# A change to a kernel

A Trainium2 kernel in raw Bass. Each change is traced through the code before it is run; then its result is given, and at the end why.

## The inputs

From the reference program:

~~~python
kernel_name = 'mk_seq_preln_d2_jaxref_r8_461a20'
~~~

The reference program's inputs, by name, type and shape:

~~~text
L0_attn_resid_pre: float32 [2, 1024, 256]
L0_attn_Wq: float32 [2048, 256]
L0_attn_Wk: float32 [2048, 256]
L0_attn_Wv: float32 [2048, 256]
L0_attn_Wo: float32 [256, 2048]
L0_ffn_w_gate_up: float32 [2048, 256]
L0_ffn_w_proj: float32 [256, 1024]
L1_attn_in_proj_weight: float32 [1024, 256]
L1_attn_conv1d_weight: float32 [512, 4]
L1_attn_x_proj_weight: float32 [160, 512]
L1_attn_dt_proj_weight: float32 [512, 128]
L1_attn_dt_proj_bias: float32 [512]
L1_attn_A_log: float32 [512, 16]
L1_attn_D: float32 [512]
L1_attn_out_proj_weight: float32 [256, 512]
L1_ffn_w_gate: float32 [256, 1024]
L1_ffn_w_up: float32 [256, 1024]
L1_ffn_w_down: float32 [1024, 256]
~~~

## The kernel

This version passes the check below. Parts that the changes do not touch are left out, as marked.

~~~python
import math
from contextlib import ExitStack
import numpy as np
import concourse.bass as bass
from concourse import mybir
F32 = mybir.dt.float32
F32R = mybir.dt.float32r
BF16 = mybir.dt.bfloat16
ACT = mybir.ActivationFunctionType
ALU = mybir.AluOpType
AX_X = mybir.AxisListType.X
P = 128
BANK = 512
B, S, D = 2, 1024, 256
KD = D // P
TILES = S // P
H, DH = 16, 128
PAIRS = H // 2
LAST_PAIR = B * PAIRS - 1
F = 4 * D
KF = F // P
GROUP = 64
DI, DN, DR, DC = 512, 16, 128, 4
DT = DI // P
RING = 4
# ... lines 26 to 34 left out
def program(nc, x_in, slopes_in, wqk_in, wv_in, wo_in, wgu0_in, wp0_in, win_in, wx_in, wdt_in,
            wout_in, vec_in, alog_in, wgu1_in, wdn1_in, out):
    ctx = ExitStack()
    with ctx:
        def sem(name):
            return ctx.enter_context(nc.semaphore(name))
        def dram(name, shape, dt):
            return nc.dram_tensor(name, shape, dt).ap()
        def place(stack, name, shape, dt=F32):
            return stack.enter_context(nc.sbuf_tensor(name, shape, dt))
        x = place(ctx, "x", [P, B * TILES, D])
        ident = place(ctx, "ident", [P, P])
# ... lines 47 to 57 left out
        skip_d = vecs[:, DT * (DC + 1):DT * (DC + 2)]
        ps = ctx.enter_context(nc.psum_tensor("ps", [P, 8, BANK], F32))
        bc_dram = dram("bc_dram", (B * 2 * DN, S), F32)
        NQ = KD * 2 * F + KF * D
        NGU = KD * 2 * F
        Q_COLS = (NGU // PAIRS, (NQ - NGU) // PAIRS)
        Q_MAX = max(Q_COLS)
        LOW_BLOCKS, HIGH_BLOCKS = 10, 26
        PLACES = 3
        mem = ExitStack()
# ... lines 68 to 110 left out
        def causal_row(k):
            u, qt = k // 8, k % 8
            at = qt * (qt + 1) // 2 + (HIGH_BLOCKS * u if qt >= 4 else 0)
# ... lines 114 to 119 left out
        sel_mem.close()
        late = ExitStack()
        diag_mem = ExitStack()
        m_dB1 = place(diag_mem, "m_dB1", [P, DN, P])
        diag_mem.close()
        win_hi = place(late, "win_hi", [P, KD, 2 * DI], F32R)
        win_lo = place(late, "win_lo", [P, KD, 2 * DI], F32R)
        wx_hi = place(late, "wx_hi", [P, DT, DR + 2 * DN], F32R)
# ... lines 128 to 135 stand in the diff
        m_xh1 = place(late, "m_xh1", [P, KD, S], F32R)
        m_xl1 = place(late, "m_xl1", [P, KD, S], F32R)
        raw_rest = place(late, "raw_rest", [P, NQ - 2 * KD * S])
        mem = ExitStack()
        gu_hi = place(mem, "gu_hi", [P, KD, 2 * F], F32R)
        gu_lo = place(mem, "gu_lo", [P, KD, 2 * F], F32R)
        dn_hi = place(mem, "dn_hi", [P, KF, D], F32R)
        dn_lo = place(mem, "dn_lo", [P, KF, D], F32R)
        f_mem = ExitStack()
        f_xn = place(f_mem, "f_xn", [P, 2, D])
        f_xh = place(f_mem, "f_xh", [P, 2, D], F32R)
# ... lines 147 to 159 left out
        g_xh = place(mem, "g_xh", [P, 2, KD, BANK], F32R)
        g_xl = place(mem, "g_xl", [P, 2, KD, BANK], F32R)
# ... lines 162 to 166 left out
        mem.close()
        mem = ExitStack()
        m_delta = place(mem, "m_delta", [P, DT, S])
        uy_mem = ExitStack()
        m_u = place(uy_mem, "m_u", [P, DT, S])
        m_y = place(uy_mem, "m_y", [P, DT, S])
        uy_mem.close()
        xc_hi = place(mem, "xc_hi", [P, DT, S], F32R)
        xc_lo = place(mem, "xc_lo", [P, DT, S], F32R)
        m_xc = place(mem, "m_xc", [P, DT, S])
# ... lines 177 to 187 stand in the diff
        m_xl0 = place(pre, "m_xl0", [P, KD, S], F32R)
        low_mem = ExitStack()
        m_xp = place(low_mem, "m_xp", [P, 2, DC - 1 + S])
        m_dl_h = place(low_mem, "m_dl_h", [P, S], F32R)
        m_dl_l = place(low_mem, "m_dl_l", [P, S], F32R)
        m_bc = place(low_mem, "m_bc", [2 * DN, S])
        low_mem.close()
        m_l = place(pre, "m_l", [P, DT, S])
        pre.close()
# ... lines 197 to 203 stand in the diff
        m_e = m_uT[:, :, :, :].rearrange("p h t c -> p (h t c)").rearrange("p (e n) -> p e n", n=S)
        m_xn1 = m_uT[:, 0, :, :]
        m_x = ((m_xh0, m_xl0), (m_xh1, m_xl1))
        m_dB = (raw_rest[:, :].rearrange("p (n q) -> p n q", q=P), m_dB1)
        m_zT = m_z[:, :, :].rearrange("p a n -> p (a n)").rearrange("p (h t c) -> p h t c", h=2, c=2 * P)
        m_yT = m_xc[:, :, :].rearrange("p a n -> p (a n)").rearrange("p (h t c) -> p h t c", h=2, c=2 * P)
        m_da = m_y
        m_uB = m_u[:, :, :].rearrange("p a n -> p (a n)").rearrange("p (r t c) -> p r t c", r=2, c=2 * P)
        m_xn = m_u[:, 0:2, :].rearrange("p a n -> p (a n)").rearrange("p (t d) -> p t d", d=D)
        ends = {e: sem(f"{e}_phases") for e in ("sp", "pe", "act", "dve", "pool")}
        seen = sem("seen")
        x_first, x_in_s, const_in = sem("x_first"), (sem("x_in0"), sem("x_in1")), sem("const_in")
# ... lines 216 to 236 left out
        (g_stat, g_mv, g_eps, g_rstd, g_xn_s, g_xt, g_xh_s, g_xl_s, g_gu, g_silu, g_hd, g_absd, g_step, g_sp, g_hh_s,
         g_hl_s, g_dn, g_res) = (
            sem(n) for n in (
                "g_stat", "g_mv", "g_eps", "g_rstd", "g_xn_ready", "g_xt_full", "g_xh_ready", "g_xl_ready",
                "g_gu_full", "g_silu", "g_h_done", "g_abs_done", "g_step", "g_sparse", "g_hh_ready", "g_hl_ready",
                "g_dn_full", "g_res"))
# ... lines 243 to 255 stand in the diff
        def phase_end(eng, me, number):
            eng.drain().then_inc(ends[me], 1)
            for other in ends:
                if other != me:
                    eng.wait_ge(ends[other], number)
        def passes(exact_weights=False):
            return ((0, 0), (1, 0)) if exact_weights else ((0, 0), (0, 1), (1, 0))
        def s_bank(n):
            return 2 * (n % 2)
        def unit(b, half, it, v, e):
            return it * (2 * RING) + ((2 * b + half) * HALF_UNITS + 2 * v + e)
        def pair(b, half, it, v):
            return it * RING + ((2 * b + half) * (HALF_UNITS // 2) + v)
        def y_block(t, e):
            return ps[:, t // 2, (t % 2) * 2 * P + e * P:(t % 2) * 2 * P + (e + 1) * P]
        def y_bank(b, e):
            if e < 2:
                return 4 + 2 * e
            return (6, 4)[e - 2] if b < B - 1 else (2, 0)[e - 2]
# ... lines 275 to 303 left out
        def _(sp):
# ... lines 305 to 360 left out
            at = 0
# ... lines 362 to 400 left out
        def pe_free(pe, p, pos, begin=False, last=False):
# ... lines 402 to 418 left out
        def pe_qk(pe, p, b, m, pos):
            pe.wait_ge(w_lo_s, p + 1)
            u, kind = m // 2, m % 2
            for c in range(2):
                bank = ps[:, s_bank(pos) + c, :]
                seq = [(a, w, k) for a, w in passes() for k in range(KD)]
# ... lines 425 to 429 left out
        def pe_qk_half(pe, m, c):
            u, kind = m // 2, m % 2
            seq = [(a, w, k) for a, w in passes() for k in range(KD)]
# ... lines 433 to 437 left out
        def pe_v(pe, p, b, m, bank):
            pe.wait_ge(wv_lo_s, p + 1)
            for t in range(4):
                tok = (4 * m + t) * P
                cols = ps[:, bank + t // 2, (t % 2) * 2 * DH:(t % 2 + 1) * 2 * DH]
                seq = [(a, w, k) for a, w in passes() for k in range(KD)]
# ... lines 444 to 474 left out
        def pe_transposes(pe, p, idx):
# ... lines 476 to 479 left out
            for r in range(r0, 4):
                at = causal_row(8 * u + 4 * g + r)[0] + j * P
# ... lines 482 to 498 left out
        def pe_out(pe, p, m, pos):
            pe.wait_ge(wo_lo_s, p + 1)
            pe.wait_ge(z_read, p * 4 + (3 + m + 2))
            for t in range(4):
                tok = (4 * m + t) * P
                cols = ps[:, s_bank(pos) + t // 2, (t % 2) * D:(t % 2 + 1) * D]
                seq = [(a, w, u) for u in range(2) for a, w in passes()]
# ... lines 506 to 606 left out
        def pe_ffn(pe, n_bodies):
# ... lines 608 to 614 left out
            def gate_up(p, j):
                pe.wait_ge(f_xt_lo, p + 1)
                for c in range(2):
                    s = 2 * j + c
                    pe.wait_ge(f_hd, p * 4 + (s + 1))
                    for half in range(2):
                        seq = [(a, w, k) for a, w in passes(True) for k in range(KD)]
# ... lines 622 to 636 left out
            def down(p, j):
                pe.wait_ge(f_ht_lo, p * 4 + (2 * j + 2 + 2))
                pe.wait_ge(f_res, p * 2 + (j + 2))
                seq = [(a, w, k) for a, w in passes(True) for k in range(KF)]
# ... lines 641 to 690 left out
        def pe_sparse(pe):
            def gate_up(u, e, part=0):
# ... lines 693 to 698 left out
                at = (2 * e + u % 2) * P
                for half in range(2):
                    seq = [(a, w, k) for a, w in passes() for k in range(KD)]
# ... lines 702 to 707 left out
            def down(u, t):
# ... lines 709 to 711 left out
                seq = [(e, a, w) for e in range(4) for a, w in passes()]
# ... lines 713 to 742 left out
        def pe_in_proj(pe, b, e, c, bank):
            hi, lo = m_x[b]
            seq = [(a, w, k) for a, w in passes() for k in range(KD)]
# ... lines 746 to 750 left out
        def pe_in_z(pe, b, t, bank):
            hi, lo = m_x[b]
            seq = [(a, w, k) for a, w in passes() for k in range(KD)]
# ... lines 754 to 765 left out
        def pe_mamba_pre(pe, b):
# ... lines 767 to 778 left out
            if b:
                pe.wait_ge(m_o_added, TILES // 2 * b)
# ... lines 781 to 811 left out
            for half in range(2):
# ... lines 813 to 817 left out
                for e in range(2):
                    pe.wait_ge(m_sp, 5 * DT * b + 3 * DT + 2 * (2 * half + e) + 2)
                    for t in range(TILES):
                        mm = nc.tensor.transpose(ps[:, 4 * half + t // 2, (t % 2) * 2 * P + e * P:
                                                    (t % 2) * 2 * P + (e + 1) * P],
# ... lines 823 to 832 stand in the diff
                                             m_uB[:, v % 2, t, e * P:(e + 1) * P], ident[:, :])
                t = TILES - 1
# ... lines 835 to 860 stand in the diff
                    expand(0, 0, v, e)
                    add_state(0, 0, v - 1, e)
            pe.wait_ge(diag_b, DIAG_POOL * (b + 1))
            pe.wait_ge(diag_b_rest, (DN - DIAG_POOL) * (b + 1))
            with pe.Fori(1, last + 1) as it:
                for v in range(RING):
                    for e in range(2):
                        expand(0, it, v, e)
                        if v:
                            add_state(0, it, v - 1, e)
                        else:
                            add_state(0, it - 1, RING - 1, e)
            for e in range(2):
                expand(1, 0, 0, e)
                add_state(0, last, RING - 1, e, end=True)
# ... lines 876 to 900 stand in the diff
                        expand(1, it, v, e)
                        if v:
                            add_state(1, it, v - 1, e)
                        else:
                            add_state(1, it - 1, RING - 1, e)
            for e in range(2):
# ... lines 907 to 929 stand in the diff
        def _(pe):
            pe.wait_ge(pool_const, 4)
            pe_attention(pe)
# ... lines 933 to 943 left out
            pe.wait_ge(scan_done, 4 + 2 * HALF_UNITS)
            pe_in_x(pe, 1, range(2))
            pe.wait_ge(yz_done, 3)
            pe_mamba_out(pe, 0, (0, 1), range(4))
            pe.wait_ge(yz_done, 4)
            pe_y_turn(pe, 0, 2)
# ... lines 950 to 959 stand in the diff
            pe_mamba_scan(pe, 1)
# ... lines 961 to 967 stand in the diff
            pe_sparse(pe)
        def act_norm(act, n, hi, bank0=0, halves=range(2)):
            for half in halves:
                for k in range(KD):
                    act.wait_ge(n_tp, 4 * n + 2 * half + k + 1)
                    nc.scalar.activation(hi[:, k, half * BANK:(half + 1) * BANK], ps[:, bank0 + 2 * half + k, :],
                                         ACT.Copy).then_inc(n_hi, 1)
        def act_attention(act):
            flat4, flat3 = "p a b c -> p (a b c)", "p a b -> p (a b)"
            def split_qk(p):
                act.wait_ge(w_in, p * 16 + 16)
                nc.scalar.activation(wqk_hi[:, :, :, :].rearrange(flat4), wqk_raw[:, :, :, :].rearrange(flat4),
                                     ACT.Copy).then_inc(w_hi_s, 1)
            def split_v(p):
                act.wait_ge(wv_in_s, p * 16 + 16)
                nc.scalar.activation(wv_hi[:, :, :].rearrange(flat3), wv_raw[:, :, :].rearrange(flat3),
                                     ACT.Copy).then_inc(w_hi_s, 1)
            def split_out(p):
                act.wait_ge(wo_in_s, p * 16 + 16)
                act.wait_ge(o_full, p * 2)
                nc.scalar.activation(wo_hi[:, :, :].rearrange(flat3), wo_raw[:, :, :].rearrange(flat3),
                                     ACT.Copy).then_inc(wo_hi_s, 1)
# ... lines 990 to 999 left out
            def v(p, m, pos):
                act.wait_ge(v_full, p * 2 + (m + 1))
                act.wait_ge(pv_done, p * 24 + (PLACES if m else PLACES - 4))
                nc.scalar.activation(v_hi[:, 4 * m:4 * m + 4, :].rearrange("p t n -> p (t n)"),
                                     ps[:, s_bank(pos):s_bank(pos) + 2, :].rearrange("p a n -> p (a n)"),
                                     ACT.Copy).then_inc(v_split, 1)
# ... lines 1006 to 1009 left out
            def copy(p, k, count, bank):
                at, n = causal_row(k)
# ... lines 1012 to 1014 left out
                nc.scalar.activation(prob[:, at:at + n], flat[:, o:o + n], ACT.Copy).then_inc(s_copied, 1)
            def exps(p, k, order=MASK_ROWS):
                at, n = causal_row(k)
# ... lines 1018 to 1020 left out
            def pts(p, idx):
# ... lines 1022 to 1024 left out
                nc.scalar.activation(turned(pt_hi, edge_hi, idx, r0), ps[:, 4 + idx % 2, r0 * P:BANK],
                                     ACT.Copy).then_inc(pt_split, 1)
            def z(p, u, g):
                act.wait_ge(pv_done, p * 24 + (HALF * u + (12 if g else 4) + PLACES))
                nc.scalar.activation(z_hi[:, u, g * BANK:(g + 1) * BANK], ps[:, 6 + g, :],
                                     ACT.Copy).then_inc(z_split, 1)
# ... lines 1031 to 1172 left out
        def act_ffn_weights(act, chunks):
            for i in chunks:
                whole, hi, _ = weight_chunks()[i]
                nc.scalar.activation(hi, whole, ACT.Copy).then_inc(fw_hi, 1)
# ... lines 1177 to 1231 left out
        def act_sparse_rows_hi(act, q):
            for k in range(KD):
                act.wait_ge(g_xt, 2 * q + k + 1)
                nc.scalar.activation(g_xh[:, q % 2, k, :], turned_rows(q, k), ACT.Copy).then_inc(g_xh_s, 1)
        def act_sparse(act):
# ... lines 1237 to 1250 left out
            def h_hi(u, c):
                toks = slice(c * BANK // 2, (c + 1) * BANK // 2)
                act.wait_ge(g_sp, 2 * u + c + 1)
                nc.scalar.activation(g_hh[:, u % 2, :, toks], g_h[:, u % 2, :, toks], ACT.Copy).then_inc(g_hh_s, 1)
# ... lines 1255 to 1281 left out
            for t in range(2, QUAD):
                act.wait_ge(g_sp, 2 * final + t)
                nc.scalar.activation(g_hh[:, final % 2, :, t * P:(t + 1) * P], g_h[:, final % 2, :, t * P:(t + 1) * P],
                                     ACT.Copy).then_inc(g_hh_s, 1)
        def mamba_weights():
# ... lines 1287 to 1293 stand in the diff
            return parts
        def act_mamba_weights(act):
# ... lines 1296 to 1301 stand in the diff
            if e >= 2:
                act.wait_ge(m_conv, DT * b + e - 1)
            for c in range(2):
                act.wait_ge(m_in_full, 16 * b + 2 * e + c + 1)
                bank = ps[:, in_bank(b, 2 * e + c), :]
                nc.scalar.activation(m_xp[:, e % 2, DC - 1 + c * BANK:DC - 1 + (c + 1) * BANK], bank,
                                     ACT.Copy).then_inc(m_in_read, 1)
                nc.scalar.activation(m_delta[:, e, c * BANK:(c + 1) * BANK], bank, ACT.Copy,
                                     scale=conv_w[:, e * DC + DC - 1:e * DC + DC]).then_inc(m_in_read, 1)
        def act_mamba_pre(act, b):
            for e in range(DT):
                act.wait_ge(m_conv, DT * b + e + 1)
                nc.scalar.activation(m_xc[:, e, :], m_delta[:, e, :], ACT.Silu).then_inc(m_silu, 1)
                act.wait_ge(m_silu, DT * b + e + 1)
                nc.scalar.activation(xc_hi[:, e, :], m_xc[:, e, :], ACT.Copy).then_inc(m_xc_hi, 1)
# ... lines 1317 to 1321 left out
            for c in range(2):
                act.wait_ge(m_xd_full, 4 * b + c + 1)
                nc.scalar.activation(m_dl_h[:, c * BANK:(c + 1) * BANK], ps[:, 2 * c, :],
                                     ACT.Copy).then_inc(m_xd_read, 1)
            for c in range(2):
                act.wait_ge(m_xd_full, 4 * b + 2 + c + 1)
                nc.scalar.activation(m_bc[:, c * BANK:(c + 1) * BANK], ps[0:2 * DN, 2 * c + 1, :],
                                     ACT.Copy).then_inc(m_xd_read, 1)
# ... lines 1330 to 1348 left out
            nc.scalar.activation(m_bT[:, :, :].rearrange("p t n -> p (t n)"), ps[:, 4, 0:2 * DN * TILES],
                                 ACT.Copy).then_inc(bt_read, 1)
            act.wait_ge(ut_full, 2 * b + 1)
            for c in range(2):
                nc.scalar.activation(m_uT[:, 0, 4 * c:4 * c + 4, :].rearrange("p t c -> p (t c)"),
                                     ps[:, 2 * c:2 * c + 2, :].rearrange("p a n -> p (a n)"),
                                     ACT.Copy).then_inc(ut0_read, 1)
# ... lines 1356 to 1358 left out
        def act_mamba_scan(act, b):
            last = DN // RING - 1
            def spread(half, it, v):
                act.wait_ge(db_done, unit(b, half, it, v, 0) + 2)
                for t in range(TILES - 1):
                    nc.scalar.activation(m_uB[:, v % 2, t, :], m_uT[:, half, t, :], ACT.Copy,
                                         scale=m_bT[:, t, bass.ds(it * RING + v, 1)]).then_inc(ub_done, 1)
            def decays(half, it, v):
                for e in range(2):
                    act.wait_ge(scan_done, unit(b, half, it, v, e) + 1)
                    nc.scalar.activation(m_da[:, 2 * (v % 2) + e, :], m_delta[:, 2 * half + e, :], ACT.Exp,
                                         scale=negA[:, bass.ds(it * (RING * DT) + (DT * v + 2 * half + e), 1)]
                                         ).then_inc(da_done, 1)
            def four(half, it, y0=False):
# ... lines 1373 to 1379 stand in the diff
            act.wait_ge(bt_read, b + 1)
            spread(0, 0, 0)
            act.wait_ge(ut_full, 2 * b + 2)
# ... lines 1383 to 1390 left out
            four(1, 1, y0=True)
            spread(1, 2, 0)
            with act.Fori(2, last) as it:
# ... lines 1394 to 1404 stand in the diff
        def act_quant(act):
            for n in range(0, 12, 2):
                act.wait_ge(q_tp, n + 1)
                nc.scalar.activation(quant_bank(n), ps[:, n % 4, :].bitcast(BF16)[:, 0:BANK],
                                     ACT.Copy).then_inc(q_ev_act, 1)
        @block.scalar
        def _(act):
# ... lines 1412 to 1419 left out
            act_in_x(act, 0, 0)
            act_in_x(act, 0, 1)
# ... lines 1422 to 1438 stand in the diff
            act_sparse(act)
        def dve_norm_stats(dve, n, b, tiles=range(TILES)):
            for t in tiles:
                nc.vector.bn_stats(stats[:, t, :], x[:, b * TILES + t, :]).then_inc(n_stat, 1)
            for t in tiles:
                dve.wait_ge(n_stat, TILES * n + t + 1)
                nc.vector.bn_aggr(mv[:, t, :], stats[:, t, :]).then_inc(n_mv, 1)
        def dve_norm_xn(dve, n, b, xn):
            dve.wait_ge(n_rstd, n + 1)
            for t in range(TILES):
                nc.vector.tensor_scalar(xn[:, t, :], x[:, b * TILES + t, :], mv[:, t, 0:1], rstd[:, t:t + 1],
                                        ALU.subtract, ALU.mult).then_inc(n_xn, 1)
        def dve_norm_lo(dve, n, lo, hi, bank0=0, halves=range(2)):
            for half in halves:
                for k in range(KD):
                    dve.wait_ge(n_hi, 4 * n + 2 * half + k + 1)
                    cols = slice(half * BANK, (half + 1) * BANK)
                    nc.vector.tensor_tensor(lo[:, k, cols], ps[:, bank0 + 2 * half + k, :],
                                            hi[:, k, cols].bitcast(F32), ALU.subtract).then_inc(n_lo, 1)
        def dve_attention(dve):
            def head_bias(p, b, u):
                dve.wait_ge(masked, p * 16 + (8 * u + 8 - 16))
                nc.vector.tensor_scalar(bias[:, u, :], ramp[:, :], slopes[:, bass.ds((p - PAIRS * b) * 2 + u, 1)],
                                        None, ALU.mult).then_inc(bias_ready, 1)
            def qk(p, m, pos):
                dve.wait_ge(hi_done, p * 4 + (m + 1))
                src = ps[:, s_bank(pos):s_bank(pos) + 2, :].rearrange("p a n -> p (a n)")
                if m % 2 == 0:
                    nc.vector.scalar_tensor_tensor(qk_lo[:, m, :], src, SCALE, qk_hi[:, m, :].bitcast(F32),
                                                   ALU.mult, ALU.subtract).then_inc(s_read, 1)
                else:
                    nc.vector.tensor_tensor(qk_lo[:, m, :], src, qk_hi[:, m, :].bitcast(F32),
                                            ALU.subtract).then_inc(s_read, 1)
# ... lines 1472 to 1481 left out
            def first_bias(u):
                nc.vector.tensor_scalar(bias[:, u, :], ramp[:, :], slopes[:, u:u + 1], None,
                                        ALU.mult).then_inc(bias_ready, 1)
            def first_xn(t):
                nc.vector.tensor_scalar(a_xn[:, t, :], x[:, t, :], mv[:, t, 0:1], rstd[:, t:t + 1],
                                        ALU.subtract, ALU.mult).then_inc(n_xn, 1)
            def mask(p, k, order=LOAD_ROWS):
                at, n = causal_row(k)
# ... lines 1490 to 1496 left out
            def pt_rest(p, idx):
                r0 = value_block(idx)[3]
                dve.wait_ge(pt_split, p * 24 + (idx + 1))
                nc.vector.tensor_tensor(turned(pt_lo, edge_lo, idx, r0), ps[:, 4 + idx % 2, r0 * P:BANK],
                                        turned(pt_hi, edge_hi, idx, r0).bitcast(F32),
                                        ALU.subtract).then_inc(pt_read, 1)
# ... lines 1503 to 1544 left out
            def q_parts(p, b):
# ... lines 1546 to 1580 left out
                def result():
                    after()
                    at = (p - PAIRS * b) * n + NGU * b
# ... lines 1584 to 1868 left out
        def dve_sparse(dve):
# ... lines 1870 to 1973 left out
            for t in range(2, QUAD):
                toks = slice(t * P, (t + 1) * P)
                dve.wait_ge(g_hh_s, 2 * final + t)
                nc.vector.tensor_tensor(g_hl[:, final % 2, :, toks], g_h[:, final % 2, :, toks],
                                        g_hh[:, final % 2, :, toks].bitcast(F32), ALU.subtract).then_inc(g_hl_s, 1)
            for i in range(2):
                residual(UNITS // 2 - 1, i)
        def dve_mamba_weights(dve):
            for n, (whole, hi, lo) in enumerate(mamba_weights()):
                dve.wait_ge(mw_hi, n + 1)
                nc.vector.tensor_tensor(lo, whole, hi.bitcast(F32), ALU.subtract).then_inc(mw_lo, 1)
# ... lines 1985 to 1988 left out
        def dve_mamba_pre(dve, b):
# ... lines 1990 to 1997 left out
            def xc_low(e):
                dve.wait_ge(m_xc_hi, DT * b + e + 1)
                nc.vector.tensor_tensor(xc_lo[:, e, :], m_xc[:, e, :], xc_hi[:, e, :].bitcast(F32),
                                        ALU.subtract).then_inc(m_xc_lo, 1)
# ... lines 2002 to 2017 left out
            for c in range(2):
                dve.wait_ge(m_xd_read, 4 * b + c + 1)
                cols = slice(c * BANK, (c + 1) * BANK)
                nc.vector.tensor_tensor(m_dl_l[:, cols], ps[:, 2 * c, :], m_dl_h[:, cols].bitcast(F32),
                                        ALU.subtract).then_inc(m_xd_lo, 1)
            dve.wait_ge(m_xd_full, 4 * (b + 1))
            k = 0
            def did(ins):
                nonlocal k
                ins.then_inc(m_sp, 1)
                k += 1
                dve.wait_ge(m_sp, 5 * DT * b + k)
            for e in range(DT):
                dve.wait_ge(m_dt_act, 4 * DT * b + 3 * e + 3)
                did(nc.vector.tensor_scalar(m_u[:, e, :], m_e[:, e, :], 1.0, -1.0, ALU.add, ALU.add))
                did(nc.vector.tensor_tensor(m_y[:, e, :], m_e[:, e, :], m_u[:, e, :], ALU.subtract))
# ... lines 2034 to 2044 left out
            for n in range(DIAG_POOL, DN):
                nc.vector.tensor_scalar(m_dB[b][:, n, :], ident[:, :], m_bT[:, TILES - 1, n:n + 1], None,
                                        ALU.mult).then_inc(diag_b_rest, 1)
        def dve_mamba_scan(dve, b):
            def state(half, it, v, es=range(2)):
                for e in es:
                    n = unit(b, half, it, v, e)
                    dve.wait_ge(da_done, n + 1)
                    dve.wait_ge(y_added, n + 5)
                    dve.wait_ge(db_done, n + 5)
                    nc.vector.tensor_tensor_scan(m_h[:, 2 * (v % 2) + e, :], m_da[:, 2 * (v % 2) + e, :], drive(e),
                                                 0.0, ALU.mult, ALU.add).then_inc(scan_done, 1)
            with dve.Fori(0, DN // RING) as it:
                for v in range(RING):
                    state(0, it, v)
            for v in range(RING):
                state(1, 0, v)
                if v == 0:
                    for c in range(2):
# ... lines 2064 to 2072 stand in the diff
                    dve_sparse_stats(dve, 0)
            with dve.Fori(3, DN // RING) as it:
                for v in range(RING):
                    state(1, it, v)
        def dve_mamba_gate(dve, b, half, c):
            dve.wait_ge(y_added, 8 + (2 * b + half + 1) * HALF_UNITS)
# ... lines 2079 to 2089 stand in the diff
                dve.wait_ge(fw_hi, i + 1)
                nc.vector.tensor_tensor(lo, whole, hi.bitcast(F32), ALU.subtract).then_inc(fw_lo, 1)
        def dve_mamba_post(dve, b):
            if b < B - 1:
                dve.wait_ge(hc_done, 2 * HALF_UNITS * (b + 1))
                dve_pad(dve)
            if b == B - 1:
                dve_mamba_end(dve)
# ... lines 2098 to 2114 stand in the diff
            for n in range(1, 12, 2):
                dve.wait_ge(q_tp, n + 1)
                nc.vector.tensor_copy(quant_bank(n), ps[:, n % 4, :].bitcast(BF16)[:, 0:BANK]).then_inc(q_ev_dve, 1)
        @block.vector
        def _(dve):
# ... lines 2120 to 2122 left out
            dve.sem_inc(scan_done, 4)
# ... lines 2124 to 2141 left out
        def pool_attention(pool):
            def clip(p, k, order=LOAD_ROWS):
                at, n = causal_row(k)
# ... lines 2145 to 2148 left out
            def norm(p, k):
                at, n = causal_row(k)
                pool.wait_ge(recip_done, row_count(p, k, EXP_ROWS))
                pool.sem_inc(seen, 1)
                nc.gpsimd.tensor_scalar(prob[:, at:at + n], prob[:, at:at + n], rinv[:, k:k + 1], 1.0,
                                        ALU.mult, ALU.mult).then_inc(norm_done, 1)
# ... lines 2155 to 2193 left out
            def first_rows(tiles, eps, ready, count):
# ... lines 2195 to 2197 left out
                nc.gpsimd.tensor_tensor(rstd[:, tiles], rstd[:, tiles], half_neg[:, tiles], ALU.pow).then_inc(ready, 1)
# ... lines 2199 to 2219 left out
        def pool_ffn(pool, n_bodies):
# ... lines 2221 to 2231 left out
            def body(p, last, rows=False):
                if not last:
                    norm(p + 1)
                for j in range(2):
# ... lines 2236 to 2240 left out
                    nc.gpsimd.tensor_scalar(f_inv[:, j:j + 1], f_ssq[:, j:j + 1], 1.0 / F, RMS_EPS,
                                            ALU.mult, ALU.add).then_inc(f_ssp, 1)
# ... lines 2243 to 2258 left out
        def pool_mamba_scan(pool, b):
            pool.wait_ge(bt_read, b + 1)
            pool.wait_ge(m_bc_out, 16 * (b + 1))
# ... lines 2262 to 2270 stand in the diff
                        pool.wait_ge(c_in[v], it * 16 + ((2 * b + half) * (DN // RING) * 16 + 16))
                        for e in range(2):
                            pool.wait_ge(scan_done, unit(b, half, it, v, e) + 5)
                            state = m_h[:, 2 * (v % 2) + e, :]
                            nc.gpsimd.tensor_tensor(state, state, m_C[:, v, :], ALU.mult).then_inc(hc_done, 1)
        @block.gpsimd
        def _(pool):
            nc.gpsimd.memset(ident[:, :], 0.0).then_inc(pool_const, 1)
            nc.gpsimd.memset(ident_bf[:, :], 0.0).then_inc(pool_const, 1)
            pool.wait_ge(pool_const, 2)
            for m in (ident, ident_bf):
# ... lines 2282 to 2285 left out
            pool.sem_inc(y_added, 8)
            pool.sem_inc(f_ssp, 2)
            pool.sem_inc(db_done, 4)
# ... lines 2289 to 2291 left out
            nc.gpsimd.affine_select(out=ramp[:, :], in_=ramp[:, :], compare_op=ALU.is_ge, fill=MASKED,
                                    base=S - P, pattern=[[-1, S]], channel_multiplier=1).then_inc(pool_const, 1)
            pool_attention(pool)
# ... lines 2295 to 2300 stand in the diff
def _alibi_slopes(n):
    start = 2 ** (-2 ** (-(math.log2(n) - 3)))
    return [start * start ** i for i in range(n)]
# ... lines 2304 to 2344 left out
~~~

## The check

Each version is built for the chip and then run in the instruction-level simulator with its race detector on. The run must end, and the outputs must be finite and agree with the reference within bounds. A version can fail by a data race, a semaphore race, a deadlock, NaN or inf, wrong values, a read of memory that it has not written, or a refusal by the build. The simulator fills memory that was never written with NaN and refuses most reads of bytes that still belong to an earlier tile.

## Change 1, to the kernel above

~~~diff
--- before.py
+++ after.py
@@ -128,8 +128,8 @@
         wx_lo = place(late, "wx_lo", [P, DT, DR + 2 * DN], F32R)
         wdt_hi = place(late, "wdt_hi", [P, DI], F32R)
         wdt_lo = place(late, "wdt_lo", [P, DI], F32R)
-        wout_hi = place(late, "wout_hi", [P, DT, D], F32R)
-        wout_lo = place(late, "wout_lo", [P, DT, D], F32R)
+        wout = place(late, "wout", [P, DT, D])
+        m_dD = place(late, "m_dD", [P, DT, P])
         raw_mem = ExitStack()
         raw = place(raw_mem, "raw", [P, NQ])
         raw_mem.close()
@@ -177,11 +177,8 @@
         z_mem = ExitStack()
         m_z = place(z_mem, "m_z", [P, DT, S])
         z_mem.close()
-        m_yh = place(mem, "m_yh", [P, DT, S], F32R)
-        t_mem = ExitStack()
-        m_uT = place(t_mem, "m_uT", [P, 2, TILES, 2 * P])
-        t_mem.close()
-        m_yl = place(mem, "m_yl", [P, DT, S], F32R)
+        m_yc = place(mem, "m_yc", [P, DT, S])
+        m_uT = place(mem, "m_uT", [P, 2, TILES, 2 * P])
         m_bT = place(mem, "m_bT", [P, TILES, 2 * DN])
         pre = ExitStack()
         m_xh0 = place(pre, "m_xh0", [P, KD, S], F32R)
@@ -197,7 +194,6 @@
         scan_mem = ExitStack()
         m_h = place(scan_mem, "m_h", [P, 4, S])
         m_C = place(scan_mem, "m_C", [P, RING, S])
-        m_dD = place(scan_mem, "m_dD", [P, DT, P])
         scan_mem.close()
         mem.close()
         late.close()
@@ -243,13 +239,13 @@
         (mw_in, mw_hi, mw_lo, m_pad, m_in_full, m_in_read, m_z_read, m_tap, m_conv, m_silu, m_xc_hi, m_xc_lo, m_xd_full,
          m_xd_read, m_xd_lo, m_bc_out, m_dt_full, m_dt_act, m_sp, m_pre, bt_full, bt_read, ut_full, ut0_read, ut1_read,
          c_in0, c_in1, c_in2, c_in3, da_done, ub_done, diag_b, diag_b_rest, diag_d,
-         db_done, scan_done, hc_done, y_added, yt_full, yz_done, y_hi, y_lo, m_o_full, m_o_added) = (
+         db_done, scan_done, hc_done, y_added, yz_done, y0_turned, y0_copied, y1_turned, y1_copied, m_o_full, m_o_added) = (
             sem(n) for n in (
                 "mw_in", "mw_hi", "mw_lo", "m_pad", "m_in_full", "m_in_read", "m_z_read", "m_tap", "m_conv", "m_silu",
                 "m_xc_hi", "m_xc_lo", "m_xd_full", "m_xd_read", "m_xd_lo", "m_bc_out", "m_dt_full", "m_dt_act",
                 "m_softplus", "m_pre", "bt_full", "bt_read", "ut_full", "ut0_read", "ut1_read",
                 "c_in0", "c_in1", "c_in2", "c_in3", "da_done", "ub_done", "diag_b", "diag_b_rest", "diag_d", "db_done",
-                "scan_done", "hc_done", "y_added", "yt_full", "yz_done", "y_hi", "y_lo", "m_o_full",
+                "scan_done", "hc_done", "y_added", "yz_done", "y0_turned", "y0_copied", "y1_turned", "y1_copied", "m_o_full",
                 "m_o_added"))
         c_in = (c_in0, c_in1, c_in2, c_in3)
         block = ctx.enter_context(nc.Block())
@@ -823,10 +819,12 @@
                                                  m_u[:, 2 * half + e, t * P:(t + 1) * P], ident[:, :])
                 mm.then_inc(ut_full, 1)
         def pe_mamba_scan(pe, b):
-            def expand(half, it, v, e):
+            def expand(half, it, v, e, after_y=False):
                 n = unit(b, half, it, v, e)
                 pe.wait_ge(scan_done, n + 3)
                 for t in range(TILES - 1):
+                    if after_y and t % 4 == 0:
+                        pe.wait_ge(y0_copied, 4 * b + 2 * e + t // 4 + 1)
                     if e == 0:
                         pe.wait_ge(ub_done, pair(b, half, it, v) * (TILES - 1) + (t + 1))
                     mm = nc.tensor.transpose(ps[:, 4 + 2 * e + t // 4, (t % 4) * P:(t % 4 + 1) * P],
@@ -835,26 +833,27 @@
                 nc.tensor.matmul(ps[:, 4 + 2 * e + t // 4, (t % 4) * P:(t % 4 + 1) * P],
                                  m_uT[:, half, t, e * P:(e + 1) * P], m_dB[b][:, bass.ds(it * RING + v, 1), :],
                                  start=True, stop=True).then_inc(db_done, 1)
-            def add_state(half, it, v, e, end=False):
+            def add_state(half, it, v, e, begin=False, end=False):
                 pe.wait_ge(hc_done, unit(b, half, it, v, e) + 1)
                 for t in range(TILES):
                     mm = nc.tensor.matmul(y_block(t, e), m_h[:, 2 * (v % 2) + e, t * P:(t + 1) * P], ident[:, :],
-                                          start=False, stop=end and e == 1 and t % 2 == 1, is_transpose=True,
+                                          start=begin and e == 0 and t % 2 == 0, stop=end and e == 1 and t % 2 == 1, is_transpose=True,
                                           skip_group_check=True)
                 mm.then_inc(y_added, 1)
-            def begin_y(half):
-                for e in range(2):
-                    pe.wait_ge(diag_d, DT * b + 2 * half + e + 1)
-                    for t in range(TILES):
-                        nc.tensor.matmul(y_block(t, e), m_xc[:, 2 * half + e, t * P:(t + 1) * P],
-                                         m_dD[:, 2 * half + e, :], start=e == 0 and t % 2 == 0, stop=False,
-                                         skip_group_check=True)
+            def add_x(half, k, begin=False):
+                e, t = k % 2, k // 2
+                nc.tensor.matmul(y_block(t, e), m_xc[:, 2 * half + e, t * P:(t + 1) * P], m_dD[:, 2 * half + e, :],
+                                 start=begin and e == 0 and t % 2 == 0, stop=False, skip_group_check=True)
+            def at(n):
+                return n // (2 * RING), n // 2 % RING, n % 2
             last = DN // RING - 1
             pe.wait_ge(diag_b, DIAG_POOL * b + 1)
             for e in range(2):
                 pe.wait_ge(ut1_read, 2 * b + e + 1)
                 expand(0, 0, 0, e)
-            begin_y(0)
+            pe.wait_ge(diag_d, DT)
+            for k in range(2 * TILES):
+                add_x(0, k, begin=True)
             for v in range(1, RING):
                 pe.wait_ge(diag_b, DIAG_POOL * b + v + 1)
                 for e in range(2):
@@ -876,25 +875,33 @@
             for e in range(2):
                 expand(1, 0, 1, e)
             pe.wait_ge(yz_done, 4 * b + 2)
-            begin_y(1)
-            for e in range(2):
-                add_state(1, 0, 0, e)
-            for v in range(2, RING):
-                for e in range(2):
-                    expand(1, 0, v, e)
-                    add_state(1, 0, v - 1, e)
-            for v in range(RING):
-                if v == 2:
-                    for e in range(2):
-                        pe.wait_ge(scan_done, unit(b, 1, 1, v, e) + 3)
-                        pe_y_turn(pe, b, e)
-                        add_state(1, 1, v - 1, e)
-                for e in range(2):
-                    if v == 2:
-                        pe.wait_ge(y_lo, DT * b + e + 1)
-                    expand(1, 1, v, e)
-                    if v != 2:
-                        add_state(1, 1 if v else 0, (v - 1) % RING, e)
+            add_state(1, *at(0), begin=True)
+            expand(1, *at(4))
+            add_state(1, *at(1), begin=True)
+            add_x(1, 0)
+            for n in range(5, 12):
+                expand(1, *at(n))
+                add_state(1, *at(n - 3))
+                add_x(1, n - 4)
+            pe.wait_ge(scan_done, unit(b, 1, *at(12)) + 3)
+            pe_y_turn(pe, b, 0)
+            expand(1, *at(12), after_y=True)
+            add_state(1, *at(9))
+            add_x(1, 8)
+            add_x(1, 9)
+            pe.wait_ge(scan_done, unit(b, 1, *at(13)) + 3)
+            pe_y_turn(pe, b, 1)
+            add_state(1, *at(10))
+            add_x(1, 10)
+            add_x(1, 11)
+            expand(1, *at(13), after_y=True)
+            add_state(1, *at(11))
+            add_x(1, 12)
+            add_x(1, 13)
+            for n in (14, 15):
+                expand(1, *at(n))
+                add_state(1, *at(n - 2))
+                add_x(1, n)
             with pe.Fori(2, last + 1) as it:
                 for v in range(RING):
                     for e in range(2):
@@ -907,23 +914,27 @@
                 add_state(1, last, RING - 1, e, end=True)
                 if b == B - 1:
                     pe.wait_ge(scan_done, 4 + 2 * B * HALF_UNITS)
-                    pe_mamba_out(pe, b, (0, 1), range(4 * e, 4 * e + 4))
+                    pe_mamba_out(pe, b, (0, 1), (range(2), range(2, 5))[e])
         def pe_y_turn(pe, b, e):
             at = y_bank(b, e)
             for t in range(TILES):
                 mm = nc.tensor.transpose(ps[:, at + t // 4, (t % 4) * P:(t % 4 + 1) * P],
                                          m_yT[:, e // 2, t, (e % 2) * P:(e % 2 + 1) * P], ident[:, :])
-            mm.then_inc(yt_full, 1)
+                if e < 2 and t % 4 == 3:
+                    mm.then_inc(y0_turned, 1)
+            if e >= 2:
+                mm.then_inc(y1_turned, 1)
         def pe_mamba_out(pe, b, ks, tiles=range(TILES)):
             for k in ks:
-                pe.wait_ge(y_lo, DT * b + k + 1)
+                if k < 2:
+                    pe.wait_ge(y0_copied, 4 * b + 2 * k + 2)
+                else:
+                    pe.wait_ge(y1_copied, 2 * b + k - 1)
             for t in tiles:
-                seq = [(a, w, k) for k in ks for a, w in passes()]
-                for i, (a, w, k) in enumerate(seq):
+                for k in ks:
                     mm = nc.tensor.matmul(ps[:, 4 * b + t // 2, (t % 2) * D:(t % 2 + 1) * D],
-                                          (m_yh, m_yl)[a][:, k, t * P:(t + 1) * P], (wout_hi, wout_lo)[w][:, k, :],
-                                          start=(k == 0 and i == 0 and t % 2 == 0),
-                                          stop=(k == DT - 1 and i == len(seq) - 1 and t % 2 == 1))
+                                          m_yc[:, k, t * P:(t + 1) * P], wout[:, k, :],
+                                          start=(k == 0 and t % 2 == 0), stop=(k == DT - 1 and t % 2 == 1))
                 if ks[-1] == DT - 1:
                     mm.then_inc(m_o_full, 1)
         @block.tensor
@@ -950,10 +961,10 @@
             pe.wait_ge(m_in_read, 16 + 4)
             pe_y_turn(pe, 0, 3)
             pe_mamba_out(pe, 0, (0, 1), range(4, TILES))
-            pe.wait_ge(y_lo, 3)
+            pe.wait_ge(y1_copied, 1)
             pe_in_x(pe, 1, range(2, 4))
             pe_mamba_out(pe, 0, (2,))
-            pe.wait_ge(y_lo, 4)
+            pe.wait_ge(y1_copied, 2)
             pe_in_x(pe, 1, range(4, 8))
             pe_mamba_out(pe, 0, (3,))
             pe_mamba_pre(pe, 1)
@@ -961,7 +972,8 @@
             pe.wait_ge(yz_done, 8)
             pe_y_turn(pe, 1, 2)
             pe_y_turn(pe, 1, 3)
-            pe.wait_ge(y_lo, 8)
+            pe_mamba_out(pe, 1, (0, 1), range(5, TILES))
+            pe.wait_ge(y1_copied, 4)
             pe_sparse_turn(pe, 0)
             pe_mamba_out(pe, 1, (2,))
             pe_mamba_out(pe, 1, (3,))
@@ -1287,7 +1299,7 @@
             flat3 = "p k n -> p (k n)"
             parts, at = [], 0
             for hi, lo, cols in ((win_hi, win_lo, KD * 2 * DI), (wx_hi, wx_lo, DT * (DR + 2 * DN)),
-                                 (wdt_hi, wdt_lo, DI), (wout_hi, wout_lo, DT * D)):
+                                 (wdt_hi, wdt_lo, DI)):
                 flat = (lambda t: t[:, :]) if hi is wdt_hi else (lambda t: t[:, :, :].rearrange(flat3))
                 parts.append((raw[:, at:at + cols], flat(hi), flat(lo)))
                 at += cols
@@ -1296,6 +1308,9 @@
             act.wait_ge(mw_in, 64)
             for whole, hi, _ in mamba_weights():
                 nc.scalar.activation(hi, whole, ACT.Copy).then_inc(mw_hi, 1)
+            at = KD * 2 * DI + DT * (DR + 2 * DN) + DI
+            nc.scalar.activation(wout[:, :, :].rearrange("p k n -> p (k n)"), raw[:, at:at + DT * D],
+                                 ACT.Copy).then_inc(mw_hi, 1)
         def act_in_x(act, b, e):
             if e == 0:
                 act.wait_ge(m_pad, b + 1)
@@ -1373,7 +1388,7 @@
                 for v in range(RING):
                     decays(half, it, v)
                     if y0 and v == 2:
-                        act_y_hi(act, b, (0, 1))
+                        act_y0(act, b)
                     if v < RING - 1:
                         spread(half, it, v + 1)
             act.wait_ge(ut0_read, 2 * (b + 1))
@@ -1394,11 +1409,17 @@
                 four(1, it)
                 spread(1, it + 1, 0)
             four(1, last)
-        def act_y_hi(act, b, tiles):
+        def act_y0(act, b):
+            for e in range(2):
+                for c in range(2):
+                    act.wait_ge(y0_turned, 4 * b + 2 * e + c + 1)
+                    nc.scalar.activation(m_yc[:, e, c * BANK:(c + 1) * BANK], ps[:, y_bank(b, e) + c, :],
+                                         ACT.Copy).then_inc(y0_copied, 1)
+        def act_y1(act, b, tiles):
             for e in tiles:
-                act.wait_ge(yt_full, DT * b + e + 1)
-                nc.scalar.activation(m_yh[:, e, :], ps[:, y_bank(b, e):y_bank(b, e) + 2, :]
-                                     .rearrange("p a n -> p (a n)"), ACT.Copy).then_inc(y_hi, 1)
+                act.wait_ge(y1_turned, 2 * b + e - 1)
+                nc.scalar.activation(m_yc[:, e, :], ps[:, y_bank(b, e):y_bank(b, e) + 2, :]
+                                     .rearrange("p a n -> p (a n)"), ACT.Copy).then_inc(y1_copied, 1)
         def quant_bank(n):
             gu, dn = (t[:, :, :].rearrange("p k n -> p (k n)") for t in (gu_hi, dn_hi))
             return gu[:, n * BANK:(n + 1) * BANK] if n < 8 else dn[:, (n - 8) * BANK:(n - 7) * BANK]
@@ -1422,17 +1443,15 @@
             act_mamba_pre(act, 0)
             act_mamba_scan(act, 0)
             act_in_x(act, 1, 0)
-            act_y_hi(act, 0, (2, 3))
+            act_y1(act, 0, (2, 3))
             act_in_x(act, 1, 1)
             act_mamba_pre(act, 1)
             act_mamba_scan(act, 1)
             act.wait_ge(fw_in, 80)
             act.wait_ge(da_done, 2 * B * HALF_UNITS)
             act_ffn_weights(act, (0, 1))
-            act_y_hi(act, 1, (2,))
-            act_ffn_weights(act, (2,))
-            act_y_hi(act, 1, (3,))
-            act_ffn_weights(act, (3,))
+            act_y1(act, 1, (2, 3))
+            act_ffn_weights(act, (2, 3))
             act_sparse_rows_hi(act, 0)
             act.wait_ge(scan_done, 4 + 2 * B * HALF_UNITS)
             act_ffn_weights(act, (4, 5))
@@ -2064,9 +2083,6 @@
                         dve_mamba_gate(dve, b, 0, c)
             for v in range(RING):
                 state(1, 1, v)
-                if v == 1:
-                    dve_mamba_y_lo(dve, b, 0)
-                    dve_mamba_y_lo(dve, b, 1)
             for v in range(RING):
                 state(1, 2, v)
                 if v == 3 and b == B - 1:
@@ -2079,11 +2095,6 @@
             nc.vector.tensor_tensor(m_yT[:, half, 4 * c:4 * c + 4, :],
                                     ps[:, 2 * c:2 * c + 2, :].rearrange("p a (t n) -> p (a t) n", t=2),
                                     m_zT[:, half, 4 * c:4 * c + 4, :], ALU.mult).then_inc(yz_done, 1)
-        def dve_mamba_y_lo(dve, b, e):
-            dve.wait_ge(y_hi, DT * b + e + 1)
-            nc.vector.tensor_tensor(m_yl[:, e, :],
-                                    ps[:, y_bank(b, e):y_bank(b, e) + 2, :].rearrange("p a n -> p (a n)"),
-                                    m_yh[:, e, :].bitcast(F32), ALU.subtract).then_inc(y_lo, 1)
         def dve_ffn_weights(dve, chunks):
             for i in chunks:
                 whole, hi, lo = weight_chunks()[i]
@@ -2098,17 +2109,12 @@
                 return
             for c in range(2):
                 dve_mamba_gate(dve, b, 1, c)
-            for e in range(2, DT):
-                dve_mamba_y_lo(dve, b, e)
         def dve_mamba_end(dve):
             b = B - 1
             for c in range(2):
                 dve_mamba_gate(dve, b, 1, c)
             dve_ffn_weights(dve, [0])
             dve_sparse_norm(dve, 0)
-            for e in range(2, DT):
-                dve_mamba_y_lo(dve, b, e)
-            dve.wait_ge(y_lo, B * DT)
             dve_sparse_rows_lo(dve, 0)
             dve_ffn_weights(dve, [1, 2, 3])
         def dve_quant(dve):
@@ -2262,9 +2268,6 @@
             for n in range(DIAG_POOL):
                 nc.gpsimd.tensor_scalar(m_dB[b][:, n, :], ident[:, :], m_bT[:, TILES - 1, n:n + 1], None,
                                         ALU.mult).then_inc(diag_b, 1)
-            for e in range(DT):
-                nc.gpsimd.tensor_scalar(m_dD[:, e, :], ident[:, :], skip_d[:, e:e + 1], None,
-                                        ALU.mult).then_inc(diag_d, 1)
             for half in range(2):
                 with pool.Fori(0, DN // RING) as it:
                     for v in range(RING):
@@ -2295,6 +2298,10 @@
             phase_end(pool, "pool", PH_A)
             pool_ffn(pool, B * TILES // 2)
             pool_norm(pool, B + 1)
+            pool.wait_ge(const_in, 48)
+            for e in range(DT):
+                nc.gpsimd.tensor_scalar(m_dD[:, e, :], ident[:, :], skip_d[:, e:e + 1], None,
+                                        ALU.mult).then_inc(diag_d, 1)
             for b in range(B):
                 pool_mamba_scan(pool, b)
             pool_sparse(pool)
~~~

### Trace

1. The hunks, in the diff's order.
- `late`: `wout_hi` and `wout_lo` become `wout` (fp32) and `m_dD`.
- `mem`: `m_yh` becomes `m_yc`, `m_yl` goes, and `m_uT` loses its overlay.
- `scan_mem` loses `m_dD`.
- Semaphores: `yt_full`, `y_hi` and `y_lo` become `y0_turned`, `y0_copied`, `y1_turned` and `y1_copied`.
- PE `expand` gains `after_y`, `add_state` gains `begin`, and `begin_y` becomes `add_x`.
- Half 1, units 0 to 15, is reordered. The output projection becomes one fp32 product, and its tiles for b=1 are split 2, 3, 3.
- PE main loop: new waits.
- ACT: one copy for `wout`, plus `act_y0` and `act_y1`. Chunk 2 now comes after both y copies.
- DVE: `dve_mamba_y_lo` and its self-wait go.
- Pool: `m_dD` is built once, after `pool_norm`.

2. Space. Per partition, `wout` is 4*256*4 = 4096 bytes and `m_dD` is 4*128*4 = 2048, against 8192 before. In `mem`, `m_yc` takes 16 KiB and `m_uT` 16 KiB, as `m_yh` and `m_yl` did. Nothing grows.

3. Aliases. In `mem` the offsets are `m_delta` 0, `xc_hi` 16, `xc_lo` 32, `m_xc` 48 and `m_yc` 64 KiB. `m_z` also starts at 64. Does an early copy destroy an unread gate? `act_y0` writes `m_yc[:, 0:2]`, the bytes of `m_zT` half 0. It waits for `y0_turned`, and PE turned only after `yz_done >= 4*b+2`, when both half-0 gates are complete. `act_y1` writes rows 2 and 3 after the half-1 gates. Batch 1's `m_z` is fed by PE work issued after `pe_mamba_out(pe, 0, (3,))`. `m_uT` keeps the offset it had, and no y data shares it now.

4. Half 1 coverage. `at(n)` maps 0 to (0,0,0), 5 to (0,2,1), 12 to (1,2,0) and 15 to (1,3,1). Expansions: 0 to 3 early, 4, 5 to 11, 12, 13, 14 and 15. Additions: 0, 1, then n-3 = 2 to 8, then 9, 10, 11, 12 and 13. The loop at it=2, v=0 adds (1,3,e), which is 14 and 15. `add_x`: 0, 1 to 7, 8 and 9, 10 and 11, 12 and 13, 14 and 15. All 16 blocks occur once.

5. Accumulation bits. Does `begin=True` on unit 1 clear unit 0's sums? The flag is `begin and e == 0 and t % 2 == 0`, so e=1 never starts. For unit 0, t=0 starts bank 0, and t=1 in the same bank finds clear bits and overwrites. Unit 1 writes the e=1 columns, also clear. The Trainium skill's PSUM page states this overwrite rule, and says an fp32 transpose does set its bits. Every half-1 `add_x` therefore adds onto a written block. Banks 0 to 3 are free because `yz_done >= 4*b+2` precedes.

6. Scan cycle. `scan_done` is seeded 4, so `expand` n waits for scans through n-2. Scan n waits `y_added >= n+5` with seed 8, hence additions through n-4. Expansion 5 needs scan 3, which needs no half-1 addition. Expansion 11 needs scan 9, hence addition 5, and additions through 7 precede it. Expansion 14 needs scan 12, hence addition 8, already done. No cycle appears.

7. The turn at unit 12. `y_bank(b,0)` is 4 and `y_bank(b,1)` is 6. Turn 0 writes banks 4 and 5 after scans through 10, the last reader there. Turn 1 waits for scans through 11, the last reader of 6 and 7. Expansion 12 waits `y0_copied` 4b+1 before bank 4 and 4b+2 before bank 5; expansion 13 waits 4b+3 and 4b+4. The t=7 matmul follows the second wait. ACT raises exactly these, waiting `y0_turned` 4b+1 to 4b+4. ACT and PE therefore touch a bank only in turn.

8. Can ACT and PE block each other there? ACT reaches `act_y0` after `decays(1,1,2)`, which needs scan 9. Spread for units 12 and 13 was issued earlier, so expansion 12 has its `ub_done`. Between the turns PE needs `hc_done` for unit 9 and scan 11. Scan 11 has its decay from v=1 and needs addition 7. All are available. ACT then spreads v=3, needing `db_done` through unit 11. It closes.

9. Second-half counts. PE raises `y1_turned` once for e=2 and e=3. ACT waits 2b+e-1: 1, 2, then 3, 4. PE waits `y1_copied` 2b+k-1: 1, 2, then 3, 4. The main-loop waits 1, 2 and 4 match the old `y_lo` 3, 4 and 8. For b=1, `y0_copied >= 8` covers k=1.

10. Output projection. Batch 1 covers tiles 0-1 (bank 4), 2-4 (banks 5, 6) and 5-7 (banks 6, 7). Tile 4 starts bank 6; tile 5 continues it without `start`. Both early parts wait for every scan, so banks 4 to 7 are idle. The turns use banks 2, 3, 0 and 1. Both operands are fp32 in SBUF, legal for a matmul. `m_o_full` still rises only with k=3.

11. Who writes `wout` before PE reads it? ACT writes it in `act_mamba_weights`. No printed PE line waits for that fourth `mw_hi`, but PE waits on `y0_copied`, raised by much later ACT instructions. The Trainium skill's ScalarE queue is strict FIFO, with completion updates attached to engine instructions. `raw` columns 3200 to 4223 are also reused by `m_xl1` (DVE) and by `m_dB[0]`. DVE formerly waited for `mw_hi` 4 and now stops at 3. Its `m_xl1` writes wait on `n_hi`, also raised by ACT. Pool waits `bt_read`, from a later ACT copy. The position of batch 1's norm relative to the weight copies is left out.

12. `mw_lo` now ends at 3. A wait for 4 would hang, but the printed lines contain none; PE lines 933 to 943 and the SP body are left out.

13. `m_dD`. Pool writes it after PH_A in `late`, where the `m_dB1` overlay covers just `win_hi`'s 8 KiB. PE waits `diag_d >= DT`, and four increments come in total, so batch 1 passes too. `const_in >= 48` fits three constant loads, whose lines are left out.

14. Tail. The removed DVE wait guarded rows written after `g_xh_s`. That follows `pe_sparse_turn`, which follows `y1_copied >= 4`. `m_yc` sits where `m_yh` sat, and its late readers are PE's `pe_mamba_out` calls. ACT's `act_y1` waits on PE turns that need only `yz_done` 8, raised before DVE waits on `fw_hi`. Chunk 2 comes later but `fw_hi` order is unchanged.

15. Weighing. No fault is shown. The riskiest new access is expansion 12 over banks 4 and 5 while y is copied out, closed by `pe.wait_ge(y0_copied, 4 * b + 2 * e + t // 4 + 1)`. The remaining risk is an unseen `mw_lo` wait or the reuse of `raw`. The forecast is a pass.

Verdict before the run: it passes the check (chance of passing: 77 in 100).

### Result

The version passed the check. It also gave the right result on a Trainium2 chip.

## Why change 1 passed

A near version failed with a data race:

~~~text
RaceCondition: Single-core race (core 0)
WRITE(m_u) without proper synchronization with prior op WRITE(m_xD) which is DVE instruction #1885, but this WRITE is only synchronized with DVE instructions through #1884.
Prior Instruction I-12583 : DVE TensorScalarPtr wait:S[m_xd_full]>=4 out=[dt.float32@m_xD_set:[[4096, 128], [1, 1024]]] in=[dt.float32@m_xc_set:[[4096, 128], [1, 1024]], dt.float32@vecs_set+20:[[24, 128], [1, 1]]] op0=AluOpType.mult reverse0=False op1=AluOpType.bypass reverse1=False apply_transpose=False is_tensor_scalar_addr=False is_scalar_tensor_tensor=False is_tensor_tensor_scan=False negate_second_output=False  update:S[xd_done]++1
[cut]
~~~

From that version to this one (the hunks that bear on the fault; 4 others are left out):

~~~diff
--- before.py
+++ after.py
@@ -130,4 +130,5 @@
         wdt_lo = place(late, "wdt_lo", [P, DI], F32R)
         wout = place(late, "wout", [P, DT, D])
+        m_dD = place(late, "m_dD", [P, DT, P])
         raw_mem = ExitStack()
         raw = place(raw_mem, "raw", [P, NQ])
@@ -171,7 +172,4 @@
         m_y = place(uy_mem, "m_y", [P, DT, S])
         uy_mem.close()
-        xd_mem = ExitStack()
-        m_xD = place(xd_mem, "m_xD", [P, DT, S])
-        xd_mem.close()
         xc_hi = place(mem, "xc_hi", [P, DT, S], F32R)
         xc_lo = place(mem, "xc_lo", [P, DT, S], F32R)
@@ -836,18 +834,17 @@
                                  m_uT[:, half, t, e * P:(e + 1) * P], m_dB[b][:, bass.ds(it * RING + v, 1), :],
                                  start=True, stop=True).then_inc(db_done, 1)
-            def add_state(half, it, v, e, end=False):
+            def add_state(half, it, v, e, begin=False, end=False):
                 pe.wait_ge(hc_done, unit(b, half, it, v, e) + 1)
                 for t in range(TILES):
                     mm = nc.tensor.matmul(y_block(t, e), m_h[:, 2 * (v % 2) + e, t * P:(t + 1) * P], ident[:, :],
-                                          start=False, stop=end and e == 1 and t % 2 == 1, is_transpose=True,
+                                          start=begin and e == 0 and t % 2 == 0, stop=end and e == 1 and t % 2 == 1, is_transpose=True,
                                           skip_group_check=True)
                 mm.then_inc(y_added, 1)
-            def begin_y(half, es=range(2)):
-                for e in es:
-                    pe.wait_ge(xd_done, DT * b + 2 * half + e + 1)
-                    for t in range(TILES):
-                        nc.tensor.matmul(y_block(t, e), m_xD[:, 2 * half + e, t * P:(t + 1) * P], ident[:, :],
-                                         start=e == 0 and t % 2 == 0, stop=False, is_transpose=True,
-                                         skip_group_check=True)
+            def add_x(half, k, begin=False):
+                e, t = k % 2, k // 2
+                nc.tensor.matmul(y_block(t, e), m_xc[:, 2 * half + e, t * P:(t + 1) * P], m_dD[:, 2 * half + e, :],
+                                 start=begin and e == 0 and t % 2 == 0, stop=False, skip_group_check=True)
+            def at(n):
+                return n // (2 * RING), n // 2 % RING, n % 2
             last = DN // RING - 1
             pe.wait_ge(diag_b, DIAG_POOL * b + 1)
@@ -2039,7 +2041,4 @@
                                         ALU.subtract).then_inc(m_xd_lo, 1)
             dve.wait_ge(m_xd_full, 4 * (b + 1))
-            for e in range(DT):
-                nc.vector.tensor_scalar(m_xD[:, e, :], m_xc[:, e, :], skip_d[:, e:e + 1], None,
-                                        ALU.mult).then_inc(xd_done, 1)
             k = 0
             def did(ins):
@@ -2300,4 +2299,8 @@
             pool_ffn(pool, B * TILES // 2)
             pool_norm(pool, B + 1)
+            pool.wait_ge(const_in, 48)
+            for e in range(DT):
+                nc.gpsimd.tensor_scalar(m_dD[:, e, :], ident[:, :], skip_d[:, e:e + 1], None,
+                                        ALU.mult).then_inc(diag_d, 1)
             for b in range(B):
                 pool_mamba_scan(pool, b)
~~~

The place nearest to breaking is the skip term's operand. Here it is the small diagonal `m_dD = place(late, "m_dD", [P, DT, P])`. Pool builds it once after PH_A, PE waits `pe.wait_ge(diag_d, DT)`, and `add_x` multiplies it with `m_xc`. Of the printed `late` overlays, `m_dB1` reaches only `win_hi`.

The near version instead had DVE write the product into `m_xD`. `xd_mem` opened right after `uy_mem.close()`, so `m_xD` began at 16 KiB in `mem`, the start of `m_u`. The message's prior write reads `vecs_set+20`, which is column DT*(DC+1) = 20, so e = 0. The later write is likely the first `did(...)` into `m_u[:, 0, :]`. Both are on DVE, but that side waits for `m_xd_full`, `m_dt_act` and `m_sp`, never for `xd_done`, so it is ordered only through #1884. The rule comes from the message, and the Vector page agrees that DVE program order alone is not a completion guarantee. A wait alone would still leave `m_u` over `m_xD` before `begin_y` read it (not run).

The later `add_x` reads of `m_xc` are safe from `m_yT`, its alias. They precede later additions on PE, and the gate waits `8 + (2 * b + half + 1) * HALF_UNITS`.

The trace in hindsight. The forecast was right. Step 13 decided it for the skip operand, with steps 4 to 8 for the reordered first 16 of the 32 units in half 1. Gap: step 3 treats `m_z` against `m_yc` but not `m_yT` against `m_xc`, although `add_x` for half 1 now reads `m_xc` much later; the gate's `y_added` wait closes it. Steps 11, 12 and 13 left points to lines not printed: batch 1's norm against the weight copies, a possible `mw_lo` wait for 4, and the three constant loads. The clean simulator run settles these for the checker: no race on `raw`, no hang on `mw_lo` or `const_in`. The chip's right result is a separate observation.

To carry over. When a product is precomputed into an overlaid buffer, compute the overlay's offset, list what else lies on its bytes, and require a completion wait or an explicit drain before the next write even on the same Vector queue, as well as the last read before it. When reads of an operand are moved later, check its aliases too.
